# A change to a kernel

A Trainium2 kernel in Tile for eight cores. Each change is traced through the code before it is run; then its result is given, and at the end why.

## The inputs

From the reference program:

~~~python
kernel_name = 'mk_macaron_d1_jaxref_r4_d1dc18'
~~~

The reference program's inputs, by name, type and shape, before any split over the cores:

~~~text
L0_attn_x: bfloat16 [16, 512, 256]
L0_attn_Wq: bfloat16 [256, 256]
L0_attn_bq: bfloat16 [256]
L0_attn_Wk: bfloat16 [256, 256]
L0_attn_bk: bfloat16 [256]
L0_attn_Wv: bfloat16 [256, 256]
L0_attn_bv: bfloat16 [256]
L0_attn_Wo: bfloat16 [256, 256]
L0_attn_bo: bfloat16 [256]
L0_ffn_sim_matrix: bfloat16 [256, 16]
L0_ffn_gates: bfloat16 [16]
L0_ffn_q_proj: bfloat16 [16, 256, 64]
L0_ffn_k_proj: bfloat16 [16, 256, 64]
L0_ffn_v_proj: bfloat16 [16, 256, 64]
L0_ffn_o_proj: bfloat16 [16, 64, 256]
~~~

## The kernel

This version passes the check below.

~~~python
import math
import concourse.bass as bass
import concourse.tile as tile
from concourse import mybir
from concourse.masks import make_identity, make_causal_mask
F32 = mybir.dt.float32
BF = mybir.dt.bfloat16
I16 = mybir.dt.int16
U16 = mybir.dt.uint16
ACT = mybir.ActivationFunctionType
ALU = mybir.AluOpType
AX = mybir.AxisListType
NCORES = 8
NB = 2
L = 512
C = 256
NE = 16
HD = 64
NH = 16
TOPK = 31
LN2 = math.log(2.0)
SC = 7168.0
ZS = (1.45, 1.65)
BIG = 128.0
TI = [float(round(SC * z)) for z in ZS]
TG = TOPK - 0.5
def input_shard_spec():
    return {"L0_attn_x": (("core_a", "core_b", "hbm"), None, None)}
def bc(ap, shape):
    return ap.to_broadcast(shape)
def kernel(tc, ins, outs):
    nc = tc.nc
    out = outs[0]
    from contextlib import ExitStack
    with ExitStack() as es:
        es.enter_context(nc.allow_low_precision(reason="bf16 operands"))
        es.enter_context(nc.allow_non_contiguous_dma(reason="small weight loads"))
        K(tc, ins, out, es).run()
class K:
    def __init__(self, tc, ins, out, es):
        self.tc, self.nc, self.ins, self.out = tc, tc.nc, ins, out
        self.const = es.enter_context(tc.tile_pool(name="const", bufs=1))
        self.big = es.enter_context(tc.tile_pool(name="bigsb", bufs=1))
        self.wk = es.enter_context(tc.tile_pool(name="wk", bufs=1))
        self.sm = es.enter_context(tc.tile_pool(name="sm", bufs=2))
        self.ab = es.enter_context(tc.tile_pool(name="ab", bufs=2))
        self.pe = es.enter_context(tc.tile_pool(name="pe", bufs=2, space=bass.MemoryType.PSUM))
        self.pd = es.enter_context(tc.tile_pool(name="pd", bufs=2, space=bass.MemoryType.PSUM))
        self.pm = es.enter_context(tc.tile_pool(name="pmm", bufs=2, space=bass.MemoryType.PSUM))
        self.pf = es.enter_context(tc.tile_pool(name="pf", bufs=1, space=bass.MemoryType.PSUM))
    def pse(self, shape=(128, 512), dt=F32):
        return self.pe.tile(list(shape), dt, tag="pe", name="pe")
    def psd(self, shape=(128, 512), dt=F32):
        return self.pd.tile(list(shape), dt, tag="pd", name="pd")
    def psm(self, shape=(128, 512), dt=F32):
        return self.pm.tile(list(shape), dt, tag="pm", name="pm")
    def psf(self, tag):
        return self.pf.tile([128, 512], F32, tag=tag, name=tag)
    def setup(self):
        nc, ins, const = self.nc, self.ins, self.const
        x = ins["L0_attn_x"]
        nc.scalar.preload_act_table_set("natural_log_exp_and_others")
        self.xin = self.ab.tile([128, 8, C], BF, name="xin", tag="MN")
        for b in range(NB):
            nc.sync.dma_start(out=self.xin[:, b * 4:b * 4 + 4, :],
                              in_=x[b, :, :].rearrange("(t p) c -> p t c", p=128))
        self.ident = const.tile([128, 128], BF, name="ident")
        make_identity(nc, self.ident[:])
        self.causal = const.tile([128, 128], BF, name="causal")
        make_causal_mask(nc, self.causal[:], -30000.0)
        sim = const.tile([128, 2, NE], BF, name="sim")
        nc.scalar.dma_start(out=sim[:], in_=ins["L0_ffn_sim_matrix"].rearrange("(t p) e -> p t e", p=128))
        gt = const.tile([1, NE], BF, name="gt")
        nc.scalar.dma_start(out=gt[:], in_=ins["L0_ffn_gates"].rearrange("(o e) -> o e", o=1))
        self.wqk = const.tile([128, 2, NE, 128], BF, name="wqk")
        self.wv = const.tile([128, 2, NE, HD], BF, name="wv")
        for ct in range(2):
            nc.scalar.dma_start(out=self.wqk[:, ct, :, 0:64],
                                in_=ins["L0_ffn_q_proj"][:, ct * 128:(ct + 1) * 128, :].rearrange("e p d -> p e d"))
            nc.sync.dma_start(out=self.wqk[:, ct, :, 64:128],
                              in_=ins["L0_ffn_k_proj"][:, ct * 128:(ct + 1) * 128, :].rearrange("e p d -> p e d"))
            nc.gpsimd.dma_start(out=self.wv[:, ct, :, :],
                                in_=ins["L0_ffn_v_proj"][:, ct * 128:(ct + 1) * 128, :].rearrange("e p d -> p e d"))
        self.wo_e = const.tile([128, 8, C], BF, name="wo_e")
        nc.gpsimd.dma_start(out=self.wo_e[:],
                            in_=ins["L0_ffn_o_proj"].rearrange("e d c -> (e d) c").rearrange("(k p) c -> p k c", p=128))
        wnat = self.ab.tile([128, 4, 2, C], BF, name="wnat", tag="MN")
        for i, n in enumerate(["Wq", "Wk", "Wv", "Wo"]):
            nc.sync.dma_start(out=wnat[:, i, :, :],
                              in_=ins["L0_attn_" + n].rearrange("(t p) c -> p t c", p=128))
        bqb = const.tile([128, 4], BF, name="bqb")
        nc.vector.memset(bqb[:], 0.0)
        for j in range(4):
            nc.scalar.dma_start(out=bqb[32 * j:32 * j + 16, :],
                                in_=ins["L0_attn_bq"].rearrange("(g j d) -> j d g", g=4, j=4, d=16)[j, :, :])
        bvc = const.tile([128, 2], BF, name="bvc")
        nc.scalar.dma_start(out=bvc[:], in_=ins["L0_attn_bv"].rearrange("(t p) -> p t", p=128))
        bo = const.tile([1, C], BF, name="bo")
        nc.scalar.dma_start(out=bo[:], in_=ins["L0_attn_bo"].rearrange("(o c) -> o c", o=1))
        self.X = [self.big.tile([128, 4, C], F32, name=f"X{b}") for b in range(NB)]
        for b in range(NB):
            nc.gpsimd.tensor_copy(out=self.X[b][:], in_=self.xin[:, b * 4:b * 4 + 4, :])
        self.epsb = const.tile([128, 1], F32, name="epsb")
        nc.vector.memset(self.epsb[:], 1e-5)
        self.nbias = const.tile([128, 1], F32, name="nbias")
        nc.vector.memset(self.nbias[:], 20.0 * LN2)
        self.nbias2 = const.tile([128, 1], F32, name="nbias2")
        nc.vector.memset(self.nbias2[:], 20.0 * LN2 - math.log(16.0))
        self.tiny = const.tile([128, 1], F32, name="tiny")
        nc.vector.memset(self.tiny[:], 1e-18)
        self.flag = const.tile([128, 16], F32, name="flag")
        nc.vector.memset(self.flag[:], 0.0)
        self.iota8 = const.tile([128, 8], F32, name="iota8")
        for i in range(8):
            nc.vector.memset(self.iota8[:, i:i + 1], float(i))
        self.bd = const.tile([128, 128], BF, name="bd")
        nc.vector.memset(self.bd[:], 0.0)
        for j in range(4):
            nc.vector.memset(self.bd[32 * j:32 * j + 32, 32 * j:32 * j + 32], 1.0)
        ones = const.tile([128, 128], BF, name="ones")
        nc.vector.memset(ones[:], 1.0)
        self.ones = ones
        self.sel = const.tile([16, 16, 128], BF, name="sel")
        nc.vector.tensor_copy(out=self.sel[:], in_=self.ident[0:16, 0:16].unsqueeze(2).to_broadcast([16, 16, 128]))
        self.sel2 = const.tile([16, 8, 2, 64], BF, name="sel2")
        nc.vector.tensor_copy(
            out=self.sel2[:].rearrange("p a b c -> p (a b) c"),
            in_=self.ident[0:16, 0:16].unsqueeze(2).to_broadcast([16, 16, 64]))
        simf = const.tile([128, 2, NE], F32, name="simf")
        nc.vector.tensor_copy(out=simf[:], in_=sim[:])
        simsqf = const.tile([128, 2, NE], F32, name="simsqf")
        nc.vector.tensor_mul(out=simsqf[:], in0=simf[:], in1=simf[:])
        onesf = const.tile([128, 128], F32, name="onesf")
        nc.vector.memset(onesf[:], 1.0)
        ps = self.psm()
        for ct in range(2):
            nc.tensor.matmul(ps[:, 0:NE], onesf[:], simsqf[:, ct, :], start=(ct == 0), stop=(ct == 1))
        ss = const.tile([128, NE], F32, name="ss")
        nc.vector.tensor_scalar_max(out=ss[:], in0=ps[:, 0:NE], scalar1=1e-24)
        nc.scalar.activation(out=ss[:], in_=ss[:], func=ACT.Ln, scale=float(2.0 ** 40))
        nc.scalar.activation(out=ss[:], in_=ss[:], func=ACT.Exp, scale=-0.5, bias=self.nbias[:])
        self.simn = const.tile([128, 2, NE], BF, name="simn")
        nc.vector.tensor_mul(out=self.simn[:], in0=simf[:], in1=ss[:].unsqueeze(1).to_broadcast([128, 2, NE]))
        ps = self.psm()
        nc.tensor.matmul(ps[:, 0:NE], ones[0:1, :], gt[:], start=True, stop=True)
        self.sig = const.tile([128, NE], F32, name="sig")
        nc.vector.tensor_scalar(out=self.sig[:], in0=ps[:, 0:NE], scalar1=-1.0, scalar2=80.0, op0=ALU.mult, op1=ALU.min)
        nc.scalar.activation(out=self.sig[:], in_=self.sig[:], func=ACT.Exp)
        nc.vector.tensor_scalar_add(out=self.sig[:], in0=self.sig[:], scalar1=1.0)
        nc.vector.reciprocal(out=self.sig[:], in_=self.sig[:])
        self.wqT = const.tile([128, 2, 4, 4, 32], BF, name="wqT")
        self.wkT = const.tile([128, 2, 4, 4, 32], BF, name="wkT")
        nc.vector.memset(self.wqT[:], 0.0)
        nc.vector.memset(self.wkT[:], 0.0)
        self.wvT = const.tile([128, 2, C], BF, name="wvT")
        self.woT = const.tile([128, 2, C], BF, name="woT")
        for i in range(4):
            ps = self.psm((128, 2, C), BF)
            for ct in range(2):
                for ot in range(2):
                    nc.tensor.transpose(ps[:, ct, ot * 128:(ot + 1) * 128], wnat[:, i, ot, ct * 128:(ct + 1) * 128], self.ident[:])
            if i < 2:
                dst = self.wqT if i == 0 else self.wkT
                for ct in range(2):
                    nc.vector.tensor_copy(out=dst[:, ct, :, :, 0:16].rearrange("p g j d -> p (g j) d"),
                                          in_=ps[:, ct, :].rearrange("p (h d) -> p h d", d=16))
            else:
                dst = self.wvT if i == 2 else self.woT
                nc.vector.tensor_copy(out=dst[:], in_=ps[:])
        self.bq4 = const.tile([128, 4], F32, name="bq4")
        nc.vector.tensor_scalar_mul(out=self.bq4[:], in0=bqb[:], scalar1=0.25)
        ps = self.psm()
        for ct in range(2):
            nc.tensor.matmul(ps[0:1, 0:C], bvc[:, ct:ct + 1], self.woT[:, ct, :], start=(ct == 0), stop=(ct == 1))
        self.brow = const.tile([1, C], BF, name="brow")
        nc.vector.tensor_add(out=self.brow[:], in0=ps[0:1, 0:C], in1=bo[:])
    def layernorm_T(self, b, want_rn):
        nc = self.nc
        X = self.X[b]
        st = self.sm.tile([128, 4, 6], F32, tag="st", name="st")
        mv = self.sm.tile([128, 4, 2], F32, tag="mv", name="mv")
        for t in range(4):
            nc.vector.bn_stats(out=st[:, t, :], in_=X[:, t, :])
            nc.vector.bn_aggr(out=mv[:, t, :], in_=st[:, t, :])
        lnv = self.sm.tile([128, 4], F32, tag="lnv", name="lnv")
        rstd = self.sm.tile([128, 4], F32, tag="rstd", name="rstd")
        nc.scalar.activation(out=lnv[:], in_=mv[:, :, 1], func=ACT.Ln, bias=self.epsb[:])
        nc.scalar.activation(out=rstd[:], in_=lnv[:], func=ACT.Exp, scale=-0.5)
        rn = None
        if want_rn:
            u = self.sm.tile([128, 4], F32, tag="u", name="u")
            rn = self.sm.tile([128, 4], F32, tag="rn", name="rn")
            nc.vector.tensor_mul(out=u[:], in0=rstd[:], in1=rstd[:])
            nc.vector.tensor_mul(out=u[:], in0=u[:], in1=mv[:, :, 1])
            nc.vector.tensor_scalar_max(out=u[:], in0=u[:], scalar1=1e-24 / 256.0)
            nc.scalar.activation(out=u[:], in_=u[:], func=ACT.Ln, scale=float(2.0 ** 40))
            nc.scalar.activation(out=rn[:], in_=u[:], func=ACT.Exp, scale=-0.5, bias=self.nbias2[:])
        xn = self.wk.tile([128, 4, C], BF, tag="xn", name="xn", bufs=2)
        for t in range(4):
            nc.vector.tensor_scalar(out=xn[:, t, :], in0=X[:, t, :], scalar1=mv[:, t, 0:1], scalar2=rstd[:, t:t + 1],
                                    op0=ALU.subtract, op1=ALU.mult)
        ps = self.psm((128, 2, L), BF)
        for ct in range(2):
            for t in range(4):
                nc.tensor.transpose(ps[:, ct, t * 128:(t + 1) * 128], xn[:, t, ct * 128:(ct + 1) * 128], self.ident[:])
        hT = self.wk.tile([128, 2, L], BF, tag="hT", name="hT", bufs=2)
        nc.vector.tensor_copy(out=hT[:], in_=ps[:])
        return hT, rn
    def ffn(self, b):
        nc = self.nc
        hT, rn = self.layernorm_T(b, True)
        ps = self.psm()
        for t in range(4):
            for ct in range(2):
                nc.tensor.matmul(ps[:, t * NE:(t + 1) * NE], hT[:, ct, t * 128:(t + 1) * 128], self.simn[:, ct, :],
                                 start=(ct == 0), stop=(ct == 1))
        S4 = [128, 4, NE]
        def gtile(nm, dt=F32):
            return self.sm.tile(S4, dt, tag=nm, name=nm, bufs=2)
        lg = gtile("lg")
        nc.vector.tensor_mul(out=lg[:], in0=ps[:, 0:64].rearrange("p (t e) -> p t e", e=NE),
                             in1=rn[:].unsqueeze(2).to_broadcast(S4))
        nc.vector.tensor_sub(out=lg[:], in0=lg[:], in1=self.sig[:].unsqueeze(1).to_broadcast(S4))
        m8 = self.sm.tile([128, 4, 8], F32, tag="m8", name="m8")
        for t in range(4):
            nc.vector.max(out=m8[:, t, :], in_=lg[:, t, :])
        gm = self.sm.tile([128, 4], F32, tag="gm", name="gm")
        nc.vector.tensor_scalar_max(out=gm[:], in0=m8[:, :, 0], scalar1=0.0)
        inact = self.sm.tile([128, 4], F32, tag="inact", name="inact")
        nc.vector.tensor_single_scalar(out=inact[:], in_=m8[:, :, 0], scalar=0.0, op=ALU.is_le)
        fb = gtile("fb")
        nc.vector.tensor_tensor(out=fb[:], in0=lg[:], in1=m8[:, :, 1:2].to_broadcast(S4), op=ALU.is_ge)
        nc.vector.tensor_mul(out=fb[:], in0=fb[:], in1=inact[:].unsqueeze(2).to_broadcast(S4))
        M = gtile("M")
        nc.vector.scalar_tensor_tensor(out=M[:], in0=lg[:], scalar=0.0, in1=fb[:], op0=ALU.is_gt, op1=ALU.max)
        ex = gtile("ex")
        nc.vector.scalar_tensor_tensor(out=ex[:], in0=lg[:], scalar=0.0, in1=gm[:].unsqueeze(2).to_broadcast(S4),
                                       op0=ALU.max, op1=ALU.subtract)
        nc.scalar.activation(out=ex[:], in_=ex[:], func=ACT.Exp)
        nc.vector.tensor_mul(out=ex[:], in0=ex[:], in1=M[:])
        sm_ = self.sm.tile([128, 4], F32, tag="sm_", name="sm_")
        nc.vector.reduce_sum(out=sm_[:], in_=ex[:], axis=AX.X)
        nc.vector.reciprocal(out=sm_[:], in_=sm_[:])
        rw = gtile("rw", BF)
        nc.vector.tensor_mul(out=rw[:], in0=ex[:], in1=sm_[:].unsqueeze(2).to_broadcast(S4))
        pst = self.psm((16, L), BF)
        for t in range(4):
            nc.tensor.transpose(pst[:, t * 128:(t + 1) * 128], rw[:, t, :], self.ident[:])
        rwT = self.wk.tile([16, L], BF, tag="rwT", name="rwT")
        nc.vector.tensor_copy(out=rwT[:], in_=pst[:])
        psqk = self.psm()
        psv = self.psm()
        for e in range(NE):
            rwb = self.wk.tile([128, L], BF, tag="rwb", name="rwb", bufs=3)
            psr = self.pse()
            nc.tensor.matmul(psr[:], self.sel[:, e, :], rwT[:], start=True, stop=True)
            nc.scalar.copy(out=rwb[:], in_=psr[:])
            G = self.wk.tile([128, 2, L], BF, tag="G", name="G", bufs=3)
            nc.vector.tensor_mul(out=G[:], in0=hT[:], in1=rwb[:].unsqueeze(1).to_broadcast([128, 2, L]))
            for ct in range(2):
                first, last = (e == 0 and ct == 0), (e == 15 and ct == 1)
                nc.tensor.matmul(psqk[:], self.wqk[:, ct, e, :], G[:, ct, :], start=first, stop=last)
                for t in range(4):
                    nc.tensor.matmul(psv[:, t * HD:(t + 1) * HD], G[:, ct, t * 128:(t + 1) * 128], self.wv[:, ct, e, :],
                                     start=(first and t == 0), stop=last, skip_group_check=True)
            if e % 2:
                yield
        qk = self.wk.tile([128, L], BF, tag="qk", name="qk")
        nc.scalar.copy(out=qk[:], in_=psqk[:])
        v2 = self.wk.tile([128, 4, 2, HD], BF, tag="v2", name="v2")
        nc.vector.tensor_copy(out=v2[:], in_=psv[:, 0:256].rearrange("p (t d) -> p t d", d=HD).unsqueeze(2).to_broadcast([128, 4, 2, HD]))
        psk = self.psm()
        nc.tensor.matmul(psk[0:64, :], self.ident[64:128, 64:128], qk[64:128, :], start=True, stop=True)
        kT = self.wk.tile([64, L], BF, tag="kT", name="kT")
        nc.scalar.mul(out=kT[:], in_=psk[0:64, :], mul=0.125)
        PT = self.wk.tile([128, 4, L], BF, tag="PT", name="PT")
        for qt in range(4):
            n = (qt + 1) * 128
            pss = self.psm()
            nc.tensor.matmul(pss[:, 0:n], qk[0:64, qt * 128:(qt + 1) * 128], kT[:, 0:n], start=True, stop=False)
            nc.tensor.matmul(pss[:, n - 128:n], self.ident[:], self.causal[:], start=False, stop=True)
            nm = self.sm.tile([128, 1], F32, tag="nm", name="nm")
            nc.vector.tensor_reduce(out=nm[:], in_=pss[:, 0:n], axis=AX.X, op=ALU.max, negate=True)
            P = self.wk.tile([128, L], BF, tag="P", name="P")
            rs = self.sm.tile([128, 1], F32, tag="rs", name="rs")
            nc.scalar.activation(out=P[:, 0:n], in_=pss[:, 0:n], func=ACT.Exp, bias=nm[:], accum_out=rs[:])
            nc.vector.reciprocal(out=rs[:], in_=rs[:])
            nc.vector.tensor_scalar_mul(out=P[:, 0:n], in0=P[:, 0:n], scalar1=rs[:])
            pt = self.psm((128, 4, 128), BF)
            for kt in range(qt + 1):
                nc.tensor.transpose(pt[:, kt, :], P[:, kt * 128:(kt + 1) * 128], self.ident[:])
            nc.vector.tensor_copy(out=PT[:, 0:qt + 1, qt * 128:(qt + 1) * 128], in_=pt[:, 0:qt + 1, :])
            yield
        psa = self.psm()
        for kt in range(4):
            nc.tensor.matmul(psa[:, kt * 128:L], v2[:, kt, :, :].rearrange("p a b -> p (a b)"), PT[:, kt, kt * 128:L],
                             start=(kt == 0), stop=(kt == 3))
        aT = self.wk.tile([128, L], BF, tag="aT", name="aT")
        nc.scalar.copy(out=aT[:], in_=psa[:])
        pso = [self.psm() for _ in range(2)]
        for kt in range(8):
            psr = self.pse()
            nc.tensor.matmul(psr[:], self.sel2[:, kt, :, :].rearrange("p a b -> p (a b)"), rwT[:], start=True, stop=True)
            rwb2 = self.wk.tile([128, L], BF, tag="rwb", name="rwb2", bufs=3)
            nc.scalar.copy(out=rwb2[:], in_=psr[:])
            mx = self.wk.tile([128, L], BF, tag="mx", name="mx", bufs=2)
            nc.vector.tensor_mul(out=mx[:], in0=aT[:], in1=rwb2[:])
            for t in range(4):
                nc.tensor.matmul(pso[t // 2][:, (t % 2) * C:(t % 2 + 1) * C], mx[:, t * 128:(t + 1) * 128], self.wo_e[:, kt, :],
                                 start=(kt == 0 and t % 2 == 0), stop=(kt == 7), skip_group_check=True)
            if kt % 4 == 3:
                yield
        for t2 in range(2):
            xs = self.X[b][:, 2 * t2:2 * t2 + 2, :].rearrange("p a b -> p (a b)")
            nc.vector.scalar_tensor_tensor(out=xs, in0=pso[t2][:], scalar=0.5, in1=xs, op0=ALU.mult, op1=ALU.add)
    def attn_begin(self, b):
        nc = self.nc
        hT, _ = self.layernorm_T(b, False)
        VA = self.wk.tile([128, 4, NH, 17], BF, tag="VA", name="VA", bufs=2)
        nc.gpsimd.memset(VA[:, :, :, 16:17], 1.0)
        for t2 in range(2):
            ps = self.psm()
            for i in range(2):
                t = 2 * t2 + i
                for ct in range(2):
                    nc.tensor.matmul(ps[:, i * C:(i + 1) * C], hT[:, ct, t * 128:(t + 1) * 128], self.wvT[:, ct, :], start=(ct == 0), stop=(ct == 1))
            nc.vector.tensor_copy(out=VA[:, 2 * t2:2 * t2 + 2, :, 0:16].rearrange("p t h d -> p (t h) d"),
                                  in_=ps[:].rearrange("p (h d) -> p h d", d=16))
        ctx = self.wk.tile([128, 4, C], BF, tag="ctx", name="ctx", bufs=2)
        hs = self.sm.tile([128, 2], F32, tag="hs", name="hs")
        nc.vector.reduce_sum(out=hs[:], in_=hT[:], axis=AX.X)
        nc.vector.tensor_scalar_mul(out=hs[:], in0=hs[:], scalar1=1.0 / L)
        hC = self.wk.tile([128, 2, L], BF, tag="hC", name="hC", bufs=2)
        for ct in range(2):
            nc.vector.tensor_scalar(out=hC[:, ct, :], in0=hT[:, ct, :], scalar1=hs[:, ct:ct + 1], scalar2=None, op0=ALU.subtract)
        return dict(hT=hT, hC=hC, VA=VA, ctx=ctx)
    def project(self, st):
        nc, g, hT = self.nc, st["g"], st["B"]["hT"]
        QT = self.wk.tile([128, L], BF, tag="QT", name="QT", bufs=6)
        QN = self.wk.tile([128, L], BF, tag="QN", name="QN", bufs=2)
        KT = self.wk.tile([128, L], BF, tag="KT", name="KT", bufs=6)
        psq = self.psm()
        for ct in range(2):
            nc.tensor.matmul(psq[:], self.wqT[:, ct, g, :, :].rearrange("p a b -> p (a b)"), hT[:, ct, :], start=(ct == 0), stop=(ct == 1))
        psk = self.psm()
        for ct in range(2):
            nc.tensor.matmul(psk[:], self.wkT[:, ct, g, :, :].rearrange("p a b -> p (a b)"), st["B"]["hC"][:, ct, :], start=(ct == 0), stop=(ct == 1))
        nc.scalar.activation(out=QT[:], in_=psq[:], func=ACT.Identity, scale=0.25, bias=self.bq4[:, g:g + 1])
        nc.vector.tensor_copy(out=KT[:], in_=psk[:])
        yield
        pkt = self.psm((128, 4, 128), BF)
        for t in range(4):
            nc.tensor.transpose(pkt[:, t, :], KT[:, t * 128:(t + 1) * 128], self.ident[:])
        Kn = self.wk.tile([128, 4, 128], BF, tag="Kn", name="Kn")
        nc.scalar.copy(out=Kn[:], in_=pkt[:])
        psc = self.psm()
        for t in range(4):
            nc.tensor.matmul(psc[:, 0:128], Kn[:, t, :], Kn[:, t, :], start=(t == 0), stop=(t == 3))
        yield
        cbd = self.wk.tile([128, 128], BF, tag="cbd", name="cbd")
        nc.vector.scalar_tensor_tensor(out=cbd[:], in0=psc[:, 0:128], scalar=1.0 / L, in1=self.bd[:], op0=ALU.mult, op1=ALU.mult)
        psy = self.psm()
        nc.tensor.matmul(psy[:], cbd[:], QT[:], start=True, stop=True)
        Z = self.wk.tile([128, L], BF, tag="Z", name="Z")
        nc.vector.tensor_mul(out=Z[:], in0=psy[:], in1=QT[:])
        psz = self.psm()
        nc.tensor.matmul(psz[:], self.bd[:], Z[:], start=True, stop=True)
        rs = self.wk.tile([128, L], F32, tag="rsd", name="rsd", bufs=1)
        nc.scalar.activation(out=rs[:], in_=psz[:], func=ACT.Ln, bias=self.tiny[:])
        rsb = self.wk.tile([128, L], BF, tag="rsb", name="rsb")
        nc.scalar.activation(out=rsb[:], in_=rs[:], func=ACT.Exp, scale=-0.5)
        nc.vector.tensor_mul(out=QN[:], in0=QT[:], in1=rsb[:])
        st.update(QT=QT, QN=QN, KT=KT)
    def s16(self, nm, bufs=2):
        return self.sm.tile([128, 16], F32, tag=nm, name=nm, bufs=bufs)
    def fold(self, fo, base, w, M, first, last):
        n = L // w
        for c in range(n):
            self.nc.tensor.matmul(fo[:, base:base + 4 * w].rearrange("p (t k) -> p t k", t=4), self.ident[:],
                                  M[:, :, c * w:(c + 1) * w], start=(first and c == 0), stop=(last and c == n - 1), skip_group_check=True)
    def gen_score(self, st):
        nc, ts, tt, stt = self.nc, self.ts, self.tt, self.stt
        D = [self.ab.tile([128, 4, L], I16, tag="D", name="D", bufs=16) for _ in range(4)]
        st["D"] = D
        fo = self.psf("fo")
        for j in range(4):
            r = slice(32 * j, 32 * j + 32)
            for qt in range(4):
                ps = self.psd()
                nc.tensor.matmul(ps[:], st["QN"][r, qt * 128:(qt + 1) * 128], st["KT"][r, :], start=True, stop=True)
                nc.scalar.activation(out=D[j][:, qt, :], in_=ps[:], func=ACT.Copy, scale=SC)
                if qt % 2:
                    yield
            for n in range(2):
                M = self.ab.tile([128, 4, L], BF, tag="M", name="M", bufs=3)
                ts(out=M[:], in0=D[j][:], scalar1=TI[n], scalar2=None, op0=ALU.is_ge)
                self.fold(fo, n * 256 + j * 64, 16, M, j == 0 and n == 0, j == 3 and n == 1)
        cAB = self.sm.tile([128, 32], F32, tag="cAB", name="cAB", bufs=2)
        nc.vector.reduce_sum(out=cAB[:], in_=fo[:].rearrange("p (t k) -> p t k", t=32), axis=AX.X)
        cA, cB = cAB[:, 0:16], cAB[:, 16:32]
        w, v, ta = self.s16("w_"), self.s16("v_"), self.s16("ta")
        tt(out=w[:], in0=cA, in1=cB, op=ALU.subtract)
        ts(out=w[:], in0=w[:], scalar1=0.5, scalar2=None, op0=ALU.max)
        nc.vector.reciprocal(out=w[:], in_=w[:])
        stt(out=w[:], in0=cA, scalar=-TG, in1=w[:], op0=ALU.add, op1=ALU.mult)
        ts(out=w[:], in0=w[:], scalar1=0.0, scalar2=1.0, op0=ALU.max, op1=ALU.min)
        ts(out=ta[:], in0=w[:], scalar1=TI[1] - TI[0], scalar2=TI[0], op0=ALU.mult, op1=ALU.add)
        ts(out=v[:], in0=cB, scalar1=-TG, scalar2=0.0, op0=ALU.add, op1=ALU.max)
        stt(out=ta[:], in0=v[:], scalar=SC / 52.0, in1=ta[:], op0=ALU.mult, op1=ALU.add)
        ts(out=v[:], in0=cA, scalar1=-TG, scalar2=0.0, op0=ALU.add, op1=ALU.min)
        stt(out=ta[:], in0=v[:], scalar=SC / 70.0, in1=ta[:], op0=ALU.mult, op1=ALU.add)
        self.to_int(ta)
        st.update(ta=ta, cA=cA, cB=cB)
    def to_int(self, t):
        MAGIC = 12582912.0
        self.ts(out=t[:], in0=t[:], scalar1=MAGIC, scalar2=None, op0=ALU.add)
        self.ts(out=t[:], in0=t[:], scalar1=-MAGIC, scalar2=None, op0=ALU.add)
    def narrow(self, st):
        nc, ts, tt, stt = self.nc, self.ts, self.tt, self.stt
        D, ta, cA, cB = st["D"], st["ta"], st["cA"], st["cB"]
        fo = self.psf("fo")
        for j in range(4):
            M = self.ab.tile([128, 4, L], BF, tag="M", name="M", bufs=3)
            for i in range(4):
                k = j * 4 + i
                ts(out=M[:, i, :], in0=D[j][:, i, :], scalar1=ta[:, k:k + 1], scalar2=None, op0=ALU.is_ge)
            self.fold(fo, j * 128, 32, M, j == 0, j == 3)
            if j % 2:
                yield
        ca = self.s16("ca")
        nc.vector.reduce_sum(out=ca[:], in_=fo[:].rearrange("p (t k) -> p t k", t=16), axis=AX.X)
        up, gB, gA, o, co, iv = [self.s16(n) for n in ("up", "gB", "gA", "o_", "co", "iv")]
        ts(out=up[:], in0=ca[:], scalar1=TG, scalar2=None, op0=ALU.is_ge)
        ts(out=gB[:], in0=ta[:], scalar1=TI[1], scalar2=None, op0=ALU.is_gt)
        ts(out=gA[:], in0=ta[:], scalar1=TI[0], scalar2=None, op0=ALU.is_ge)
        tt(out=o[:], in0=up[:], in1=gB[:], op=ALU.max)
        tt(out=o[:], in0=o[:], in1=gA[:], op=ALU.mult)
        tt(out=co[:], in0=cB, in1=cA, op=ALU.subtract)
        tt(out=co[:], in0=co[:], in1=o[:], op=ALU.mult)
        stt(out=co[:], in0=co[:], scalar=0.01, in1=cA, op0=ALU.add, op1=ALU.add)
        tt(out=co[:], in0=co[:], in1=ca[:], op=ALU.subtract)
        nc.vector.reciprocal(out=co[:], in_=co[:])
        ts(out=o[:], in0=o[:], scalar1=TI[0] - TI[1], scalar2=-TI[0], op0=ALU.mult, op1=ALU.add)
        tt(out=o[:], in0=o[:], in1=ta[:], op=ALU.add)
        tt(out=iv[:], in0=o[:], in1=co[:], op=ALU.mult)
        ts(out=iv[:], in0=iv[:], scalar1=SC / 150.0, scalar2=SC / 25.0, op0=ALU.max, op1=ALU.min)
        inval = self.s16("inval")
        stt(out=inval[:], in0=gA[:], scalar=-1.0, in1=gB[:], op0=ALU.add, op1=ALU.add)
        tt(out=inval[:], in0=inval[:], in1=up[:], op=ALU.mult)
        tt(out=inval[:], in0=inval[:], in1=gA[:], op=ALU.subtract)
        ts(out=inval[:], in0=inval[:], scalar1=1.0, scalar2=None, op0=ALU.add)
        stt(out=o[:], in0=iv[:], scalar=-SC / 60.0, in1=inval[:], op0=ALU.add, op1=ALU.mult)
        tt(out=iv[:], in0=iv[:], in1=o[:], op=ALU.subtract)
        tb, nb, acc = self.s16("tb"), self.s16("nb"), self.s16("acc")
        stt(out=tb[:], in0=ca[:], scalar=-TG, in1=iv[:], op0=ALU.add, op1=ALU.mult)
        tt(out=tb[:], in0=tb[:], in1=ta[:], op=ALU.add)
        self.to_int(tb)
        ts(out=nb[:], in0=tb[:], scalar1=-1.0, scalar2=0.5, op0=ALU.mult, op1=ALU.add)
        for k in range(16):
            jk = self.wk.tile([128, L], BF, tag="jk", name="jk", bufs=1)
            nc.scalar.activation(out=jk[:], in_=D[k // 4][:, k % 4, :], func=ACT.Sign, bias=nb[:, k:k + 1], accum_out=acc[:, k:k + 1])
            if k % 4 == 3:
                yield
        dv, sg, of, ix = self.s16("dv"), self.s16("sg"), self.s16("of"), self.s16("ix")
        ts(out=dv[:], in0=acc[:], scalar1=0.5, scalar2=256.0 - TG, op0=ALU.mult, op1=ALU.add)
        up2 = self.s16("up2")
        ts(out=up2[:], in0=dv[:], scalar1=0.0, scalar2=None, op0=ALU.is_ge)
        ts(out=sg[:], in0=up2[:], scalar1=-2.0, scalar2=1.0, op0=ALU.mult, op1=ALU.add)
        tt(out=of[:], in0=sg[:], in1=tb[:], op=ALU.mult)
        stt(out=of[:], in0=of[:], scalar=-1.0, in1=up2[:], op0=ALU.mult, op1=ALU.subtract)
        stt(out=ix[:], in0=dv[:], scalar=-1.0, in1=dv[:], op0=ALU.mult, op1=ALU.max)
        tt(out=self.flag[:], in0=self.flag[:], in1=ix[:], op=ALU.max)
        st.update(sg=sg, of=of, ix=ix)
    def select(self, st):
        nc, ts, tt, stt = self.nc, self.ts, self.tt, self.stt
        D, sg, of, ix = st["D"], st["sg"], st["of"], st["ix"]
        m8 = self.sm.tile([128, 16, 8], F32, tag="m8s", name="m8s")
        for k2 in range(8):
            y = self.ab.tile([128, 2, L], I16, tag="y", name="y", bufs=3)
            for i in range(2):
                k = 2 * k2 + i
                nc.gpsimd.tensor_scalar(out=y[:, i, :], in0=D[k // 4][:, k % 4, :], scalar1=sg[:, k:k + 1], scalar2=of[:, k:k + 1], op0=ALU.mult, op1=ALU.add)
                nc.vector.max(out=m8[:, k, :], in_=y[:, i, :].bitcast(U16))
            yield
        oh = self.sm.tile([128, 16, 8], F32, tag="oh", name="oh")
        stt(out=oh[:], in0=ix[:].unsqueeze(2).to_broadcast([128, 16, 8]), scalar=-0.5,
            in1=self.iota8[:].unsqueeze(1).to_broadcast([128, 16, 8]), op0=ALU.add, op1=ALU.is_equal)
        tt(out=oh[:], in0=oh[:], in1=m8[:], op=ALU.mult)
        T = self.s16("T")
        nc.vector.reduce_sum(out=T[:], in_=oh[:], axis=AX.X)
        stt(out=T[:], in0=T[:], scalar=-65536.0, in1=of[:], op0=ALU.add, op1=ALU.subtract)
        tt(out=T[:], in0=T[:], in1=sg[:], op=ALU.mult)
        st["T"] = T
    def gen_attend(self, st):
        nc, ts, tt, stt = self.nc, self.ts, self.tt, self.stt
        g, D, T, QT, KT, VA, ctx = st["g"], st["D"], st["T"], st["QT"], st["KT"], st["B"]["VA"], st["B"]["ctx"]
        av = self.psf("av")
        for j in range(4):
            r = slice(32 * j, 32 * j + 32)
            MN = self.ab.tile([128, 4, L], BF, tag="MN", name="MN", bufs=2)
            for i in range(4):
                k = j * 4 + i
                ts(out=MN[:, i, :], in0=D[j][:, i, :], scalar1=T[:, k:k + 1], scalar2=-BIG, op0=ALU.is_lt, op1=ALU.mult)
            ET = self.ab.tile([128, 4, L], BF, tag="ET", name="ET", bufs=2)
            for kt in range(4):
                ps = self.pse()
                nc.tensor.matmul(ps[:], KT[r, kt * 128:(kt + 1) * 128], QT[r, :], start=True, stop=True)
                for qt in range(4):
                    nc.tensor.matmul(ps[:, qt * 128:(qt + 1) * 128], MN[:, qt, kt * 128:(kt + 1) * 128], self.ident[:], start=False, stop=True,
                                     skip_group_check=True)
                nc.scalar.activation(out=ET[:, kt, :], in_=ps[:], func=ACT.Exp)
                if kt % 2:
                    yield
            for qt in range(4):
                o = (qt * 4 + j) * 17
                for kt in range(4):
                    nc.tensor.matmul(av[:, o:o + 17], ET[:, kt, qt * 128:(qt + 1) * 128], VA[:, kt, 4 * g + j, :],
                                     start=(kt == 0), stop=(kt == 3))
        avv = av[:, 0:272].rearrange("p (t j d) -> p t j d", t=4, j=4)
        rc = self.sm.tile([128, 16], F32, tag="rc", name="rc")
        nc.vector.reciprocal(out=rc[:].rearrange("p (t j) -> p t j", t=4), in_=avv[:, :, :, 16])
        nc.vector.tensor_mul(out=ctx[:, :, 64 * g:64 * g + 64].rearrange("p t (j d) -> p t j d", j=4), in0=avv[:, :, :, 0:16],
                             in1=rc[:].rearrange("p (t j) -> p t j", t=4).unsqueeze(3).to_broadcast([128, 4, 4, 16]))
    def attn_out(self, b, ctx):
        nc = self.nc
        ps = self.psm((128, 2, L), BF)
        for ct in range(2):
            for t in range(4):
                nc.tensor.transpose(ps[:, ct, t * 128:(t + 1) * 128], ctx[:, t, ct * 128:(ct + 1) * 128], self.ident[:])
        cT = self.wk.tile([128, 2, L], BF, tag="hT", name="cT", bufs=2)
        nc.scalar.copy(out=cT[:], in_=ps[:])
        for t2 in range(2):
            pso = self.psm()
            for i in range(2):
                t = t2 * 2 + i
                for ct in range(2):
                    nc.tensor.matmul(pso[:, i * C:(i + 1) * C], cT[:, ct, t * 128:(t + 1) * 128], self.woT[:, ct, :],
                                     start=(ct == 0), stop=False)
                nc.tensor.matmul(pso[:, i * C:(i + 1) * C], self.ones[0:1, :], self.brow[:], start=False, stop=True)
            xs = self.X[b][:, 2 * t2:2 * t2 + 2, :].rearrange("p a b -> p (a b)")
            nc.vector.tensor_add(out=xs, in0=pso[:], in1=xs)
    def gather(self, b):
        nc, tc = self.nc, self.tc
        mine = self.wk.tile([128, 4, C], BF, tag="xn", name=f"mine{b}", bufs=2)
        nc.vector.tensor_copy(out=mine[:], in_=self.X[b][:])
        ov = self.out.rearrange("(r b) (t p) c -> b t p r c", b=2, p=128)
        for t in range(4):
            every = self.ab.tile([128, 8, C], BF, tag="D", name=f"every{b}{t}", bufs=16)
            with tc.collective(replica_groups=[list(range(8))], shared_outs=[every[:]], sems=1) as cc:
                (recv,) = cc.sems
                cc.remote_dma_broadcast_einops(every[:], mine[:, t, :], remote_sem=recv, repeat="R p f -> S p R f")
                cc.wait_inc(recv, 16, acquire=[every[:]])
            eng = nc.sync if t % 2 == 0 else nc.scalar
            eng.dma_start(out=ov[b, t, :, :, :], in_=every[:])
    def run(self):
        nc = self.nc
        self.ts, self.tt, self.stt = nc.vector.tensor_scalar, nc.vector.tensor_tensor, nc.vector.scalar_tensor_tensor
        self.setup()
        sts = {}
        def drain(*gens):
            gens = list(gens)
            while gens:
                for gn in list(gens):
                    try:
                        next(gn)
                    except StopIteration:
                        gens.remove(gn)
        drain(self.ffn(0))
        B = self.attn_begin(0)
        for g in range(4):
            sts[g] = dict(g=g, B=B)
        drain(self.project(sts[0]))
        for it in range(11):
            gens = []
            if it < 8:
                gens.append(self.gen_score(sts[it]))
            if 0 <= it - 3 < 8:
                gens.append(self.gen_attend(sts[it - 3]))
            if 0 <= it - 1 < 8:
                gens.append(self.narrow(sts[it - 1]))
            if 0 <= it - 2 < 8:
                gens.append(self.select(sts[it - 2]))
            if it == 3:
                B = self.attn_begin(1)
                for g in range(4):
                    sts[4 + g] = dict(g=g, B=B)
            if it + 1 < 8:
                gens.append(self.project(sts[it + 1]))
            if it == 1:
                gens.append(self.ffn(1))
            if it == 8:
                gens.append(self.ffn(0))
            drain(*gens)
            if it == 6:
                self.attn_out(0, sts[3]["B"]["ctx"])
            if it == 8:
                self.gather(0)
        self.attn_out(1, sts[7]["B"]["ctx"])
        drain(self.ffn(1))
        self.gather(1)
~~~

## The check

Each version is built for the chip and then run in the instruction-level simulator with its race detector on. The run must end, and the outputs must be finite and agree with the reference within bounds. A version can fail by a data race, a semaphore race, a deadlock, NaN or inf, wrong values, a read of memory that it has not written, or a refusal by the build. The simulator fills memory that was never written with NaN and refuses most reads of bytes that still belong to an earlier tile. Tile gives a tile its slot at its first write; tiles of one tag take their slots in the order in which the code first writes them, while other ready work may be reordered; a deadlock over slots is found when the kernel is built. The race detector takes semaphore waits and drains, with what follows from them, as order. Queue order serves between TensorE's matmuls and transposes, except in the row-tile case below; on another engine it does not order a compute instruction's write after an earlier compute instruction's read, whatever the distance. It also counts as data races, when nothing orders them, two engines on one PSUM bank and 32-partition quadrant, reads included; two matmuls from different row tiles of one tiling mode into one bank and quadrant; and two Pool instructions in which different Q7 cores both read or both write the same 16 partitions, the cores being counted from each operand's start partition. A wait on an engine's compute instruction covers its earlier compute instructions. Most reads of SBUF or PSUM bytes last written under another tensor's name are refused, padding included.

## Change 1, to the kernel above

~~~diff
--- before.py
+++ after.py
@@ -60,46 +60,46 @@
         nc, ins, const = self.nc, self.ins, self.const
         x = ins["L0_attn_x"]
         nc.scalar.preload_act_table_set("natural_log_exp_and_others")
+        sy = nc.sync
         self.xin = self.ab.tile([128, 8, C], BF, name="xin", tag="MN")
+        sim = const.tile([128, 2, NE], BF, name="sim")
+        gt = const.tile([1, NE], BF, name="gt")
+        self.wqk = const.tile([128, 2, NE, 128], BF, name="wqk")
+        self.wv = const.tile([128, 2, NE, HD], BF, name="wv")
+        self.wo_e = const.tile([128, 8, C], BF, name="wo_e")
         for b in range(NB):
-            nc.sync.dma_start(out=self.xin[:, b * 4:b * 4 + 4, :],
-                              in_=x[b, :, :].rearrange("(t p) c -> p t c", p=128))
+            sy.dma_start(out=self.xin[:, b * 4:b * 4 + 4, :], in_=x[b, :, :].rearrange("(t p) c -> p t c", p=128))
+            if b == 0:
+                sy.dma_start(out=sim[:], in_=ins["L0_ffn_sim_matrix"].rearrange("(t p) e -> p t e", p=128))
+                sy.dma_start(out=gt[:], in_=ins["L0_ffn_gates"].rearrange("(o e) -> o e", o=1))
+        for ct in range(2):
+            for o, n in ((0, "q"), (64, "k")):
+                sy.dma_start(out=self.wqk[:, ct, :, o:o + 64],
+                             in_=ins["L0_ffn_%s_proj" % n][:, ct * 128:(ct + 1) * 128, :].rearrange("e p d -> p e d"))
         self.ident = const.tile([128, 128], BF, name="ident")
         make_identity(nc, self.ident[:])
+        for ct in range(2):
+            nc.gpsimd.dma_start(out=self.wv[:, ct, :, :],
+                                in_=ins["L0_ffn_v_proj"][:, ct * 128:(ct + 1) * 128, :].rearrange("e p d -> p e d"))
         self.causal = const.tile([128, 128], BF, name="causal")
         make_causal_mask(nc, self.causal[:], -30000.0)
-        sim = const.tile([128, 2, NE], BF, name="sim")
-        nc.scalar.dma_start(out=sim[:], in_=ins["L0_ffn_sim_matrix"].rearrange("(t p) e -> p t e", p=128))
-        gt = const.tile([1, NE], BF, name="gt")
-        nc.scalar.dma_start(out=gt[:], in_=ins["L0_ffn_gates"].rearrange("(o e) -> o e", o=1))
-        self.wqk = const.tile([128, 2, NE, 128], BF, name="wqk")
-        self.wv = const.tile([128, 2, NE, HD], BF, name="wv")
-        for ct in range(2):
-            nc.scalar.dma_start(out=self.wqk[:, ct, :, 0:64],
-                                in_=ins["L0_ffn_q_proj"][:, ct * 128:(ct + 1) * 128, :].rearrange("e p d -> p e d"))
-            nc.sync.dma_start(out=self.wqk[:, ct, :, 64:128],
-                              in_=ins["L0_ffn_k_proj"][:, ct * 128:(ct + 1) * 128, :].rearrange("e p d -> p e d"))
-            nc.gpsimd.dma_start(out=self.wv[:, ct, :, :],
-                                in_=ins["L0_ffn_v_proj"][:, ct * 128:(ct + 1) * 128, :].rearrange("e p d -> p e d"))
-        self.wo_e = const.tile([128, 8, C], BF, name="wo_e")
-        nc.gpsimd.dma_start(out=self.wo_e[:],
-                            in_=ins["L0_ffn_o_proj"].rearrange("e d c -> (e d) c").rearrange("(k p) c -> p k c", p=128))
         wnat = self.ab.tile([128, 4, 2, C], BF, name="wnat", tag="MN")
-        for i, n in enumerate(["Wq", "Wk", "Wv", "Wo"]):
-            nc.sync.dma_start(out=wnat[:, i, :, :],
-                              in_=ins["L0_attn_" + n].rearrange("(t p) c -> p t c", p=128))
         bqb = const.tile([128, 4], BF, name="bqb")
         nc.vector.memset(bqb[:], 0.0)
+        bvc = const.tile([128, 2], BF, name="bvc")
+        bo = const.tile([1, C], BF, name="bo")
+        sy.dma_start(out=self.wo_e[:], in_=ins["L0_ffn_o_proj"].rearrange("e d c -> (e d) c").rearrange("(k p) c -> p k c", p=128))
+        for i, n in enumerate(["Wq", "Wk", "Wv", "Wo"]):
+            sy.dma_start(out=wnat[:, i, :, :], in_=ins["L0_attn_" + n].rearrange("(t p) c -> p t c", p=128))
         for j in range(4):
-            nc.scalar.dma_start(out=bqb[32 * j:32 * j + 16, :],
-                                in_=ins["L0_attn_bq"].rearrange("(g j d) -> j d g", g=4, j=4, d=16)[j, :, :])
-        bvc = const.tile([128, 2], BF, name="bvc")
-        nc.scalar.dma_start(out=bvc[:], in_=ins["L0_attn_bv"].rearrange("(t p) -> p t", p=128))
-        bo = const.tile([1, C], BF, name="bo")
-        nc.scalar.dma_start(out=bo[:], in_=ins["L0_attn_bo"].rearrange("(o c) -> o c", o=1))
+            sy.dma_start(out=bqb[32 * j:32 * j + 16, :],
+                         in_=ins["L0_attn_bq"].rearrange("(g j d) -> j d g", g=4, j=4, d=16)[j, :, :])
+        sy.dma_start(out=bvc[:], in_=ins["L0_attn_bv"].rearrange("(t p) -> p t", p=128))
+        sy.dma_start(out=bo[:], in_=ins["L0_attn_bo"].rearrange("(o c) -> o c", o=1))
+        self.raw = (wnat, bqb, bvc, bo)
         self.X = [self.big.tile([128, 4, C], F32, name=f"X{b}") for b in range(NB)]
         for b in range(NB):
-            nc.gpsimd.tensor_copy(out=self.X[b][:], in_=self.xin[:, b * 4:b * 4 + 4, :])
+            (nc.vector if b == 0 else nc.gpsimd).tensor_copy(out=self.X[b][:], in_=self.xin[:, b * 4:b * 4 + 4, :])
         self.epsb = const.tile([128, 1], F32, name="epsb")
         nc.vector.memset(self.epsb[:], 1e-5)
         self.nbias = const.tile([128, 1], F32, name="nbias")
@@ -122,10 +122,6 @@
         self.ones = ones
         self.sel = const.tile([16, 16, 128], BF, name="sel")
         nc.vector.tensor_copy(out=self.sel[:], in_=self.ident[0:16, 0:16].unsqueeze(2).to_broadcast([16, 16, 128]))
-        self.sel2 = const.tile([16, 8, 2, 64], BF, name="sel2")
-        nc.vector.tensor_copy(
-            out=self.sel2[:].rearrange("p a b c -> p (a b) c"),
-            in_=self.ident[0:16, 0:16].unsqueeze(2).to_broadcast([16, 16, 64]))
         simf = const.tile([128, 2, NE], F32, name="simf")
         nc.vector.tensor_copy(out=simf[:], in_=sim[:])
         simsqf = const.tile([128, 2, NE], F32, name="simsqf")
@@ -148,6 +144,9 @@
         nc.scalar.activation(out=self.sig[:], in_=self.sig[:], func=ACT.Exp)
         nc.vector.tensor_scalar_add(out=self.sig[:], in0=self.sig[:], scalar1=1.0)
         nc.vector.reciprocal(out=self.sig[:], in_=self.sig[:])
+    def setup_attn(self):
+        nc, const = self.nc, self.const
+        wnat, bqb, bvc, bo = self.raw
         self.wqT = const.tile([128, 2, 4, 4, 32], BF, name="wqT")
         self.wkT = const.tile([128, 2, 4, 4, 32], BF, name="wkT")
         nc.vector.memset(self.wqT[:], 0.0)
@@ -250,18 +249,24 @@
         nc.vector.tensor_copy(out=rwT[:], in_=pst[:])
         psqk = self.psm()
         psv = self.psm()
-        for e in range(NE):
+        G = {}
+        def scale(e):
             rwb = self.wk.tile([128, L], BF, tag="rwb", name="rwb", bufs=3)
             psr = self.pse()
             nc.tensor.matmul(psr[:], self.sel[:, e, :], rwT[:], start=True, stop=True)
             nc.scalar.copy(out=rwb[:], in_=psr[:])
-            G = self.wk.tile([128, 2, L], BF, tag="G", name="G", bufs=3)
-            nc.vector.tensor_mul(out=G[:], in0=hT[:], in1=rwb[:].unsqueeze(1).to_broadcast([128, 2, L]))
+            G[e] = self.wk.tile([128, 2, L], BF, tag="G", name="G", bufs=3)
+            nc.vector.tensor_mul(out=G[e][:], in0=hT[:], in1=rwb[:].unsqueeze(1).to_broadcast([128, 2, L]))
+        scale(0)
+        scale(1)
+        for e in range(NE):
+            if e + 2 < NE:
+                scale(e + 2)
             for ct in range(2):
                 first, last = (e == 0 and ct == 0), (e == 15 and ct == 1)
-                nc.tensor.matmul(psqk[:], self.wqk[:, ct, e, :], G[:, ct, :], start=first, stop=last)
+                nc.tensor.matmul(psqk[:], self.wqk[:, ct, e, :], G[e][:, ct, :], start=first, stop=last)
                 for t in range(4):
-                    nc.tensor.matmul(psv[:, t * HD:(t + 1) * HD], G[:, ct, t * 128:(t + 1) * 128], self.wv[:, ct, e, :],
+                    nc.tensor.matmul(psv[:, t * HD:(t + 1) * HD], G[e][:, ct, t * 128:(t + 1) * 128], self.wv[:, ct, e, :],
                                      start=(first and t == 0), stop=last, skip_group_check=True)
             if e % 2:
                 yield
@@ -276,12 +281,12 @@
         PT = self.wk.tile([128, 4, L], BF, tag="PT", name="PT")
         for qt in range(4):
             n = (qt + 1) * 128
-            pss = self.psm()
+            pss = self.pse()
             nc.tensor.matmul(pss[:, 0:n], qk[0:64, qt * 128:(qt + 1) * 128], kT[:, 0:n], start=True, stop=False)
             nc.tensor.matmul(pss[:, n - 128:n], self.ident[:], self.causal[:], start=False, stop=True)
             nm = self.sm.tile([128, 1], F32, tag="nm", name="nm")
             nc.vector.tensor_reduce(out=nm[:], in_=pss[:, 0:n], axis=AX.X, op=ALU.max, negate=True)
-            P = self.wk.tile([128, L], BF, tag="P", name="P")
+            P = self.wk.tile([128, L], BF, tag="P", name="P", bufs=2)
             rs = self.sm.tile([128, 1], F32, tag="rs", name="rs")
             nc.scalar.activation(out=P[:, 0:n], in_=pss[:, 0:n], func=ACT.Exp, bias=nm[:], accum_out=rs[:])
             nc.vector.reciprocal(out=rs[:], in_=rs[:])
@@ -298,15 +303,21 @@
         aT = self.wk.tile([128, L], BF, tag="aT", name="aT")
         nc.scalar.copy(out=aT[:], in_=psa[:])
         pso = [self.psm() for _ in range(2)]
-        for kt in range(8):
+        mx = {}
+        def mix(kt):
             psr = self.pse()
-            nc.tensor.matmul(psr[:], self.sel2[:, kt, :, :].rearrange("p a b -> p (a b)"), rwT[:], start=True, stop=True)
+            nc.tensor.matmul(psr[:], self.sel[:, 2 * kt:2 * kt + 2, 0:64], rwT[:], start=True, stop=True)
             rwb2 = self.wk.tile([128, L], BF, tag="rwb", name="rwb2", bufs=3)
             nc.scalar.copy(out=rwb2[:], in_=psr[:])
-            mx = self.wk.tile([128, L], BF, tag="mx", name="mx", bufs=2)
-            nc.vector.tensor_mul(out=mx[:], in0=aT[:], in1=rwb2[:])
+            mx[kt] = self.wk.tile([128, L], BF, tag="mx", name="mx", bufs=3)
+            nc.vector.tensor_mul(out=mx[kt][:], in0=aT[:], in1=rwb2[:])
+        mix(0)
+        mix(1)
+        for kt in range(8):
+            if kt + 2 < 8:
+                mix(kt + 2)
             for t in range(4):
-                nc.tensor.matmul(pso[t // 2][:, (t % 2) * C:(t % 2 + 1) * C], mx[:, t * 128:(t + 1) * 128], self.wo_e[:, kt, :],
+                nc.tensor.matmul(pso[t // 2][:, (t % 2) * C:(t % 2 + 1) * C], mx[kt][:, t * 128:(t + 1) * 128], self.wo_e[:, kt, :],
                                  start=(kt == 0 and t % 2 == 0), stop=(kt == 7), skip_group_check=True)
             if kt % 4 == 3:
                 yield
@@ -383,18 +394,24 @@
         D = [self.ab.tile([128, 4, L], I16, tag="D", name="D", bufs=16) for _ in range(4)]
         st["D"] = D
         fo = self.psf("fo")
-        for j in range(4):
-            r = slice(32 * j, 32 * j + 32)
+        for jp in range(2):
             for qt in range(4):
-                ps = self.psd()
-                nc.tensor.matmul(ps[:], st["QN"][r, qt * 128:(qt + 1) * 128], st["KT"][r, :], start=True, stop=True)
-                nc.scalar.activation(out=D[j][:, qt, :], in_=ps[:], func=ACT.Copy, scale=SC)
+                pair = []
+                for j in (2 * jp, 2 * jp + 1):
+                    r = slice(32 * j, 32 * j + 32)
+                    ps = self.psd()
+                    nc.tensor.matmul(ps[:], st["QN"][r, qt * 128:(qt + 1) * 128], st["KT"][r, :], start=True, stop=True)
+                    pair.append(ps)
+                for i, j in enumerate((2 * jp, 2 * jp + 1)):
+                    nc.scalar.activation(out=D[j][:, qt, :], in_=pair[i][:], func=ACT.Copy, scale=SC)
                 if qt % 2:
                     yield
-            for n in range(2):
-                M = self.ab.tile([128, 4, L], BF, tag="M", name="M", bufs=3)
-                ts(out=M[:], in0=D[j][:], scalar1=TI[n], scalar2=None, op0=ALU.is_ge)
-                self.fold(fo, n * 256 + j * 64, 16, M, j == 0 and n == 0, j == 3 and n == 1)
+            for j in (2 * jp, 2 * jp + 1):
+                for n in range(2):
+                    M = self.ab.tile([128, 4, L], BF, tag="M", name="M", bufs=3)
+                    ts(out=M[:], in0=D[j][:], scalar1=TI[n], scalar2=None, op0=ALU.is_ge)
+                    self.fold(fo, n * 256 + j * 64, 16, M, j == 0 and n == 0, j == 3 and n == 1)
+                yield
         cAB = self.sm.tile([128, 32], F32, tag="cAB", name="cAB", bufs=2)
         nc.vector.reduce_sum(out=cAB[:], in_=fo[:].rearrange("p (t k) -> p t k", t=32), axis=AX.X)
         cA, cB = cAB[:, 0:16], cAB[:, 16:32]
@@ -495,27 +512,33 @@
         nc, ts, tt, stt = self.nc, self.ts, self.tt, self.stt
         g, D, T, QT, KT, VA, ctx = st["g"], st["D"], st["T"], st["QT"], st["KT"], st["B"]["VA"], st["B"]["ctx"]
         av = self.psf("av")
-        for j in range(4):
-            r = slice(32 * j, 32 * j + 32)
-            MN = self.ab.tile([128, 4, L], BF, tag="MN", name="MN", bufs=2)
-            for i in range(4):
-                k = j * 4 + i
-                ts(out=MN[:, i, :], in0=D[j][:, i, :], scalar1=T[:, k:k + 1], scalar2=-BIG, op0=ALU.is_lt, op1=ALU.mult)
-            ET = self.ab.tile([128, 4, L], BF, tag="ET", name="ET", bufs=2)
+        for jp in range(2):
+            js = (2 * jp, 2 * jp + 1)
+            MN, ET = {}, {}
+            for j in js:
+                MN[j] = self.ab.tile([128, 4, L], BF, tag="MN", name="MN", bufs=2)
+                for i in range(4):
+                    k = j * 4 + i
+                    ts(out=MN[j][:, i, :], in0=D[j][:, i, :], scalar1=T[:, k:k + 1], scalar2=-BIG, op0=ALU.is_lt, op1=ALU.mult)
+                ET[j] = self.ab.tile([128, 4, L], BF, tag="ET", name="ET", bufs=2)
             for kt in range(4):
-                ps = self.pse()
-                nc.tensor.matmul(ps[:], KT[r, kt * 128:(kt + 1) * 128], QT[r, :], start=True, stop=True)
+                ps = {}
+                for j in js:
+                    r = slice(32 * j, 32 * j + 32)
+                    ps[j] = self.pse()
+                    nc.tensor.matmul(ps[j][:], KT[r, kt * 128:(kt + 1) * 128], QT[r, :], start=True, stop=True)
+                for j in js:
+                    for qt in range(4):
+                        nc.tensor.matmul(ps[j][:, qt * 128:(qt + 1) * 128], MN[j][:, qt, kt * 128:(kt + 1) * 128], self.ident[:], start=False, stop=True,
+                                         skip_group_check=True)
+                    nc.scalar.activation(out=ET[j][:, kt, :], in_=ps[j][:], func=ACT.Exp)
+                yield
+            for j in js:
                 for qt in range(4):
-                    nc.tensor.matmul(ps[:, qt * 128:(qt + 1) * 128], MN[:, qt, kt * 128:(kt + 1) * 128], self.ident[:], start=False, stop=True,
-                                     skip_group_check=True)
-                nc.scalar.activation(out=ET[:, kt, :], in_=ps[:], func=ACT.Exp)
-                if kt % 2:
-                    yield
-            for qt in range(4):
-                o = (qt * 4 + j) * 17
-                for kt in range(4):
-                    nc.tensor.matmul(av[:, o:o + 17], ET[:, kt, qt * 128:(qt + 1) * 128], VA[:, kt, 4 * g + j, :],
-                                     start=(kt == 0), stop=(kt == 3))
+                    o = (qt * 4 + j) * 17
+                    for kt in range(4):
+                        nc.tensor.matmul(av[:, o:o + 17], ET[j][:, kt, qt * 128:(qt + 1) * 128], VA[:, kt, 4 * g + j, :],
+                                         start=(kt == 0), stop=(kt == 3))
         avv = av[:, 0:272].rearrange("p (t j d) -> p t j d", t=4, j=4)
         rc = self.sm.tile([128, 16], F32, tag="rc", name="rc")
         nc.vector.reciprocal(out=rc[:].rearrange("p (t j) -> p t j", t=4), in_=avv[:, :, :, 16])
@@ -566,6 +589,7 @@
                     except StopIteration:
                         gens.remove(gn)
         drain(self.ffn(0))
+        self.setup_attn()
         B = self.attn_begin(0)
         for g in range(4):
             sts[g] = dict(g=g, B=B)
~~~

### Trace

1. The hunks in order.
 - Setup loads: 19 loads now sit on `sy`, `wv` stays on `nc.gpsimd`, and `xin` and `wnat` still use tag `MN`. `self.raw` keeps `wnat, bqb, bvc, bo`. The `X[0]` copy moves to `nc.vector`.
 - `sel2` is removed.
 - `setup_attn` is split off and called after `drain(self.ffn(0))`.
 - FFN expert loop: `scale(e)` runs two experts ahead; tags `rwb`, `G` and `pe`.
 - FFN attention: `pss` moves from tag `pm` to `pe`; `P` gets two buffers.
 - FFN output: `mix(kt)` runs two ahead, `mx` gets three buffers, and the stationary operand is `self.sel[:, 2 * kt:2 * kt + 2, 0:64]`.
 - `gen_score`: j in pairs, two `pd` tiles live, folds after the pair, yields moved.
 - `gen_attend`: j in pairs, with two `MN`, two `ET` and two `pe` tiles live.

2. Setup, names and first reads. `sim` and `gt` are read by `simf` and the gate matmul in `setup`, and both have DMAs above. `wqk` gets columns 0:64 from "q" and 64:128 from "k" for both ct, so all 128 columns are filled. `bqb` is memset over 128 partitions before its four DMAs write 16 rows each; the tile is the same, so the overlap is a tracked dependency. `setup_attn` unpacks the four raw tiles and uses `self.ident`, `nc` and `const`; it needs no `ins`. `wqT`, `wkT`, `wvT`, `woT`, `bq4` and `brow` are first read by `attn_begin`, `project` and `attn_out`, all later than the call. `ffn(0)` uses none of them.

3. Does `wnat` lose its slot by living longer? `MN` has two slots of 4096 bytes: `xin` takes one, `wnat` (4·2·256·2 = 4096) the other. The next `MN` first write is in `gen_attend` at it = 3, after `setup_attn`. Nothing evicts `wnat` while it is needed.

4. Pool work. `make_identity`, the `wv` loads, the mask and the `X[1]` copy keep operands that start at partition 0, so each Q7 core stays on its own partitions. The `X[0]` copy on VectorE has one SBUF source and an fp32 result, which is a legal cast. `X[0]` is read later through tile dependencies.

5. Expert loop, by hand. `scale(0)`, `scale(1)`, then at e = 0 `scale(2)`: three `G` slots are full. The matmuls at e = 0 read `G[0]`. At e = 1, `scale(3)` needs the slot of `G[0]`, whose readers stand earlier in the code. At e = 8, `scale(10)` takes the slot of `G[7]`. At e = 14 and 15 no scale is issued. `rwb` is freed by its multiply, and `psr` by its `nc.scalar.copy`. No slot is awaited from a later reader. `first` and `last` are unchanged, so `psqk` starts once, and `psv` starts once with its other columns overwriting on clear bits.

6. Can `pm` deadlock at it = 1, where `project(2)` and `ffn(1)` interleave? `psqk` and `psv` hold both `pm` slots across yields, and `pkt` comes next. `pkt` waits until `qk` or `v2` is copied. The expert loop needs only `pe`, `rwb` and `G`, none used by `project` or `gen_score`. Eight yields fall in the expert loop, so `pkt`, `psc`, `psy` and `psz` are ordered before the FFN's `psk`, as their code order says. They do not depend on the FFN beyond the slot. The chain is one-directional.

7. `pss` on `pe`. At qt = 0 it is written by K = 64 and K = 128 matmuls, read by the reduce on VectorE, then by the Exp on ScalarE. The Exp takes `bias=nm[:]`, so the two engines' reads of this bank are ordered by data. `pt` stays on `pm` and is freed by the copy into `PT`. At it = 8 `gen_attend(5)` shares `pe`, but each side allocates and consumes its tiles before yielding, so no `pe` tile is held across a turn. No `pm` user other than the FFN runs there.

8. `mix` operand. `sel[k, e, m]` is `ident[k, e]`; the slice gives [16, 2, 64], that is 128 columns: 64 for expert 2kt, then 64 for 2kt+1. The removed `sel2[p, kt, a, c]` held `ident[p, 2kt+a]`, the same values. At kt = 7 the slice is 14:16, in bounds. Is a two-level stationary pattern legal? The column steps are 128 and 1 elements, and dim 0 remains the partition. The Trainium skill's page on SBUF says an operand is a start address with step/count pairs in a four-dimensional layout, which has room for this. The printed lines give no builder refusal, though no other stationary operand here is left in this form; some doubt remains.

9. `mx` slots: `mix(0..2)` fill three; `mix(3)` at kt = 1 needs `mx[0]`, read at kt = 0. `pso[1]` may need the slot of `psa`, freed by the `aT` copy, which the mixes need anyway. Space: `sel2` gave back 8·2·64·2 = 2048 bytes per partition; `P` and `mx` add 1024 each, so the change is zero.

10. `gen_score`. Per qt two `pd` tiles are written from row tiles 2jp and 2jp+1, in separate banks. The next qt's tile waits for the Copy that reads the old one, which itself waits for its matmul. Thus a matmul from another row tile into a reused bank is ordered through ScalarE, rather than by queue order alone.

11. Folds and `fo`. Fold order stays j = 0..3, n = 0, 1; the only start is at j = 0, n = 0, c = 0, so later columns overwrite on clear bits. `fo` has one slot shared with `narrow`. Rounds 1 and 2 of `narrow` fold into its `fo`; `gen_score` first writes its own in round 3, while the freeing `ca` reduction stands later in that round. Can that lock? The reduction needs only folds already issued, and `narrow` needs no further `M`, so the two waiting `M` tiles of three block nobody it relies on. The slot frees, and the round number is as before: yields at rounds 1, 2, then the first folds at 3.

12. `D` has 16 slots, four per iteration, held from score to attend three iterations later: 16 live. At it = 4 the group of it = 0 was fully read by attend at it = 3. First writes now go D[0], D[1], then D[2], D[3], still within one group.

13. `gen_attend`. `MN` and `ET` each take both slots at jp = 0; jp = 1 waits for the mask matmuls and the `av` matmuls of jp = 0, all earlier in code. Within a kt, `ps[j0]` and `ps[j1]` take both `pe` banks; masks and Exp empty each before the next kt. The K = 32 start and the K = 128 mask adds into one bank use different tiling modes, and the two row tiles never share a bank without an Exp between. `av` groups remain contiguous in kt and cover 16·17 = 272 columns.

14. Weighing. Every slot wait leads to a reader whose inputs are available, values are the same rearranged, and space is unchanged. The riskiest new access is the strided `sel` stationary slice in `mix`; the definition `self.sel` as a broadcast of `ident` closes its values, and the step/count form of operands supports its legality. A build refusal there ranks first among remaining risks, a slot cycle second. The forecast is that the version passes.

Verdict before the run: it passes the check (chance of passing: 83 in 100).

### Result

The version was refused by the build.

~~~text
AssertionError: matmul: the stationary operand (lhsT) lowers to [[2048, 16], [128, 2], [1, 64]], which must be a [K, M] pattern with exactly one free dimension (got 3 dims including the partition dim); slice or rearrange lhsT so its free dims merge (the compiler back end: "RHS AP can only have one free dimension")
~~~

## Trying a fix

The message rejects a stationary operand that lowers to [[2048, 16], [128, 2], [1, 64]]: 16 partitions at a row pitch of 2048 elements, then two free dimensions where one is allowed. `sel` is [16, 16, 128], so its row holds 16·128 = 2048 elements, and `self.sel[:, 2 * kt:2 * kt + 2, 0:64]` in `mix` gives exactly these pairs. The 64 columns kept of each 128 leave a gap, so the pairs cannot merge. The removed `sel2` was dense and was merged by `rearrange`. This repair is to supply 64 columns of expert 2kt and then 64 of 2kt+1 in one run. Flattened `sel` has it from 2kt·128 + 64: columns 64 to 127 of expert 2kt, then 0 to 63 of 2kt+1. This keeps `sel2` removed. The other stationary operands have one free dimension or merge into one.

~~~diff
--- before.py
+++ after.py
@@ -307,5 +307,6 @@
         def mix(kt):
             psr = self.pse()
-            nc.tensor.matmul(psr[:], self.sel[:, 2 * kt:2 * kt + 2, 0:64], rwT[:], start=True, stop=True)
+            o = kt * 256 + 64
+            nc.tensor.matmul(psr[:], self.sel[:].rearrange("p e m -> p (e m)")[:, o:o + 128], rwT[:], start=True, stop=True)
             rwb2 = self.wk.tile([128, L], BF, tag="rwb", name="rwb2", bufs=3)
             nc.scalar.copy(out=rwb2[:], in_=psr[:])
~~~

The window lowers to 16 partitions and 128 elements at step 1, a [K, M] pattern. At kt = 7 it covers 1856 to 1983 of 2048. The values equal those of `sel2`, and no tile or byte is added. The window itself brings little risk; the build stopped early, so a slot cycle or a race in the paired score and attend loops could still show. The recounted slots release in code order, which favours a pass. Chance of passing: 86 in 100.

The patched version passed the check.

The run confirms that the flattened window builds and that its values agree with the reference, in the simulator and not on a chip. The patch cures the fault for the check, which found no race or deadlock in the rest of the change. It adds no order and gives up nothing: `sel2` stays removed and no space is taken. Building `sel2` again would also give an operand that merges into one free dimension, at 2048 bytes per partition; that version was not run.

## Why change 1 failed

The deciding rule comes from the message: lhsT must be a [K, M] pattern with exactly one free dimension.

The passing kernel was protected by `sel2`, shape [16, 8, 2, 64]: there the outer step is 64, the length of the inner run.

On a chip. The build refuses this version, so no program exists and nothing reaches a chip.

The trace in hindsight. Step 8 went wrong. It reached the right line, worked out steps of 128 and 1, and asked whether a two-level stationary pattern is legal. It then leaned on the four-dimensional operand layout, which the Trainium skill's SBUF page gives for operands in general, and assumed that the builder allows the same for lhsT. The message sets a narrower rule for that operand.

The printed code held the warning. Step 8 itself noted that "no other stationary operand here is left in this form". `wqT`, `wkT`, `v2` and the removed `sel2` are all merged by `rearrange` before they become lhsT. The moving operands in `fold` keep two free dimensions, so the care is particular to the stationary side.

Step 14 repeated the same inference, that the step/count form of operands supports the slice's legality; it ranked this refusal first among the risks and still forecast a pass. Step 2 has a slip that decides nothing: `woT` is first read in `setup_attn` itself, by the matmul that feeds `brow`, after `woT` is written. Step 8's values for the operand hold, and so do step 5's slot count, with `G[10]` after `G[7]`, and step 9's space total. The patched version passed with the rest of the change as it was.

To carry over. When a change replaces a matmul's stationary operand by a slice of a larger tile, compute its free steps and check that they merge into one: a contiguous partial slice of the inner dimension, of more than one element, across two outer indices does not.
